# A change to a kernel

A Trainium2 kernel in Tile for eight cores. Each change is traced through the code before it is run; then its result is given, and at the end why.

## The inputs

From the reference program:

~~~python
kernel_name = 'mk_adj_preln_d4_adj_r2_0ffb12'
~~~

The reference program's inputs, by name, type and shape, before any split over the cores:

~~~text
x: bfloat16 [8, 2048, 128]
adj: bfloat16 [2048, 2048]
L0_gnn_W: bfloat16 [128, 128]
L1_gnn_W: bfloat16 [128, 128]
L1_gnn_a: bfloat16 [256, 1]
L2_gnn_Wg0: bfloat16 [128, 128]
L2_gnn_bg0: bfloat16 [128]
L2_gnn_Wg1: bfloat16 [128, 128]
L2_gnn_bg1: bfloat16 [128]
L2_gnn_Wih: bfloat16 [4, 512, 128]
L2_gnn_Whh: bfloat16 [4, 512, 128]
L2_gnn_bih: bfloat16 [4, 512]
L2_gnn_bhh: bfloat16 [4, 512]
L3_gnn_W1: bfloat16 [256, 128]
L3_gnn_b1: bfloat16 [256]
L3_gnn_g1: bfloat16 [256]
L3_gnn_be1: bfloat16 [256]
L3_gnn_W2: bfloat16 [128, 256]
L3_gnn_b2: bfloat16 [128]
L3_gnn_g2: bfloat16 [128]
L3_gnn_be2: bfloat16 [128]
~~~

## The kernel

This version passes the check below.

~~~python
import concourse.bass as bass
from concourse import masks, mybir
from concourse.libnrt import PhysicalAddress, get_dma_mask_from_physical, logical_to_physical_core_id
BF = mybir.dt.bfloat16
F32 = mybir.dt.float32
ALU = mybir.AluOpType
ACT = mybir.ActivationFunctionType
AX = mybir.AxisListType.X
GRP = [list(range(8))]
EPS = 1e-5
def input_shard_spec():
    return {"x": (("core_a", "core_b", "hbm"), None, None)}
def kernel(tc, ins, outs):
    nc = tc.nc
    V, S_, G_, PE, SY = nc.vector, nc.scalar, nc.gpsimd, nc.tensor, nc.sync
    out = outs[0]
    adj = ins["adj"]
    pid = nc.sync.partition_id()
    with (
        tc.sbuf_pool(name="const", bufs=1) as C,
        tc.sbuf_pool(name="work", bufs=1) as W,
        tc.psum_pool(name="ps", bufs=1) as PS,
    ):
        E1 = tc.sbuf_pool(name="early", bufs=1)
        X = E1.__enter__()
        class Ring:
            def __init__(self, banks):
                self.b, self.i = banks, 0
            def __call__(self, shape, dt, name="rb"):
                k = self.b[self.i % len(self.b)]
                self.i += 1
                return PS.tile(shape, dt, name=name, tag=f"b{k}")
        def bank(i, shape=(128, 512), dt=F32, name="bk"):
            return PS.tile(list(shape), dt, name=name, tag=f"b{i}")
        idn = C.tile([128, 128], BF, name="idn")
        masks.make_identity(nc, idn[:])
        ones = C.tile([128, 128], BF, name="ones")
        V.memset(ones[:], 1.0)
        zeros = C.tile([128, 512], BF, name="zeros")
        V.memset(zeros[:], 0.0)
        mhalf = C.tile([128, 16], F32, name="mhalf")
        V.memset(mhalf[:], -0.5)
        def zstart(ps_ap):
            PE.matmul(ps_ap, lhsT=zeros[:, 0:128], rhs=zeros[:, 0:ps_ap.shape[-1]], start=True, stop=False, skip_group_check=True)
        def after(a, b):
            tc.add_manual_dep(a.ins, b.ins.name, mybir.DependencyInfo(mybir.DependencyClass.NoSync, mybir.DependencyReason.DATA), reason="issue order")
        def throttle(a, b):
            tc.add_manual_dep(a.ins, b.ins.name, mybir.DependencyInfo(mybir.DependencyClass.Sync, mybir.DependencyReason.DATA), reason="few loads in flight")
        SM = X.tile([128, 16, 2048], BF, name="SM")
        AT = C.tile([128, 16, 2048], BF, name="AT")
        xin = X.tile([128, 16, 129], BF, name="xin", tag="xin")
        off = pid * 256
        asl, acol = [], []
        for t in range(2):
            a = X.tile([128, 2048], BF, name=f"asl{t}", tag="pt", bufs=2)
            SY.dma_start(out=a[:], in_=adj[bass.ds(off + t * 128, 128), :])
            asl.append(a)
        for t in range(2):
            a = X.tile([128, 8, 256], BF, name=f"acol{t}", tag="ptp", bufs=2)
            SY.dma_start(out=a[:], in_=adj[t * 1024:(t + 1) * 1024, bass.ds(off, 256)].rearrange("(t p) m -> p t m", p=128))
            acol.append(a)
        w0 = C.tile([128, 128], BF, name="w0")
        w1e = C.tile([128, 130], BF, name="w1e")
        wg0 = C.tile([128, 128], BF, name="wg0")
        wg1 = C.tile([128, 128], BF, name="wg1")
        l3w1 = W.tile([128, 2, 128], BF, name="l3w1")
        l3w2 = W.tile([128, 2, 128], BF, name="l3w2")
        rows = W.tile([64, 128], BF, name="rows")
        V.memset(rows[:], 0.0)
        bgr = C.tile([1, 2, 128], BF, name="bgr")
        bg0b = C.tile([128, 128], BF, name="bg0b")
        dgb = C.tile([128, 16, 1], BF, name="dgb")
        rowlist = [("L1_gnn_a", 2), ("L2_gnn_bg0", 1), ("L2_gnn_bg1", 1), ("L3_gnn_g1", 2), ("L3_gnn_be1", 2),
                   ("L3_gnn_g2", 1), ("L3_gnn_be2", 1), ("L2_gnn_bih", 16), ("L2_gnn_bhh", 16)]
        rpos, r = {}, 0
        small = [(w1e[:, 0:128], ins["L1_gnn_W"][:, :])]
        for nm, n in rowlist:
            src = ins[nm]
            src = src.rearrange("a b -> (a b)") if len(src.shape) == 2 else src[:]
            small.append((rows[r:r + n, :], src.rearrange("(r c) -> r c", c=128)))
            rpos[nm] = r
            r += n
        small += [
            (l3w1[:], ins["L3_gnn_W1"].rearrange("(b q) d -> q b d", q=128)),
            (l3w2[:], ins["L3_gnn_W2"].rearrange("q (b h) -> q b h", b=2)),
            (wg0[:], ins["L2_gnn_Wg0"][:, :]), (wg1[:], ins["L2_gnn_Wg1"][:, :]),
            (bg0b[:], ins["L2_gnn_bg0"][:].unsqueeze(0).to_broadcast([128, 128])),
            (bgr[:, 1, :], ins["L2_gnn_bg1"][:].unsqueeze(0)),
            (dgb[:], bass.AP(adj.tensor if hasattr(adj, "tensor") else adj, 0, [[2049, 128], [2049 * 128, 16], [1, 1]]))]
        S_.dma_start(out=xin[:, :, 0:128], in_=ins["x"][0].rearrange("(t p) f -> p t f", p=128))
        S_.dma_start(out=w0[:], in_=ins["L0_gnn_W"][:, :])
        fly = []
        for k in range(16):
            d = SY.dma_start(out=SM[:, k, :], in_=adj[k * 128:(k + 1) * 128, :])
            if 3 <= k < 9:
                throttle(d, fly[k - 3])
            fly.append(d)
            if k >= 8:
                for d, s in small[(k - 8) * 2:(k - 8) * 2 + 2]:
                    SY.dma_start(out=d, in_=s)
        for d, s in small[16:]:
            SY.dma_start(out=d, in_=s)
        tp = Ring([4, 5, 6, 7])
        dpk = W.tile([128, 2, 4], F32, name="dpk")
        for t in range(2):
            rj = W.tile([128, 2048], BF, name="rj", tag="h")
            S_.activation(rj[:], asl[t][:], ACT.Copy, accum_out=dpk[:, t, 2:3])
        pcs = bank(0, [128, 2], name="pcs")
        for t in range(2):
            for j in range(16):
                PE.matmul(pcs[:, t:t + 1], lhsT=acol[j // 8][:, j % 8, t * 128:(t + 1) * 128], rhs=ones[:, 0:1], start=(j == 0), stop=(j == 15), skip_group_check=True)
        V.tensor_copy(dpk[:, :, 3], pcs[:])
        for t in range(2):
            for hf in range(2):
                p = tp([128, 1024], BF)
                for j in range(8):
                    PE.transpose(p[:, j * 128:(j + 1) * 128], acol[hf][:, j, t * 128:(t + 1) * 128], idn[:])
                ssl = W.tile([128, 1024], BF, name="ssl", tag="zc", bufs=3)
                V.tensor_tensor(ssl[:], p[:], asl[t][:, hf * 1024:(hf + 1) * 1024], ALU.add)
                S_.activation(ssl[:], ssl[:], ACT.Relu, accum_out=dpk[:, t, hf:hf + 1])
        ds = W.tile([128, 2], F32, name="ds")
        e0 = W.tile([128, 2], F32, name="e0")
        pk = W.tile([128, 2, 3], F32, name="pk")
        V.tensor_copy(pk[:, :, 1:3], dpk[:, :, 2:4])
        V.tensor_tensor(ds[:], dpk[:, :, 0], dpk[:, :, 1], ALU.add)
        V.tensor_scalar(e0[:], ds[:], 0.0, 2.0, ALU.is_equal, ALU.mult)
        V.scalar_tensor_tensor(ds[:], ds[:], 1.0, e0[:], ALU.mult, ALU.add)
        V.tensor_scalar(ds[:], ds[:], 0.5, None, ALU.mult)
        G_.tensor_tensor(pk[:, :, 0], ds[:], mhalf[:, 0:2], ALU.pow)
        dd = W.tile([128, 16, 3], F32, name="dd")
        with tc.collective(replica_groups=GRP, shared_outs=[dd[:]], sems=1) as cc:
            (recv,) = cc.sems
            n = cc.remote_dma_broadcast_einops(dd[:].rearrange("p (r t) k -> p r (t k)", r=8), pk[:].rearrange("p t k -> p (t k)"), remote_sem=recv, repeat="R p f -> S p R f")
            got_dd = cc.wait_inc(recv, n, acquire=[dd[:]])
        q = C.tile([128, 16], F32, name="q")
        iq = C.tile([128, 16], F32, name="iq")
        nhq = C.tile([128, 16], F32, name="nhq")
        V.tensor_copy(q[:], dd[:, :, 0])
        V.reciprocal(iq[:], q[:])
        V.tensor_scalar(nhq[:], q[:], -0.5, None, ALU.mult)
        xt = C.tile([128, 16, 128], F32, name="xt")
        def ln_stats(src, ts, rs=None):
            nt = len(ts)
            st = W.tile([128, 4, 6], F32, name="st", tag="st", bufs=2)
            mv = W.tile([128, 4, 2], F32, name="mv", tag="mv", bufs=4)
            if rs is None:
                rs = W.tile([128, 4], F32, name="rs", tag="rs", bufs=4)
            for u, t in enumerate(ts):
                V.bn_stats(st[:, u, :], src[:, t, :])
                V.bn_aggr(mv[:, u, :], st[:, u, :])
            V.tensor_scalar(rs[:, 0:nt], mv[:, 0:nt, 1], EPS, None, ALU.add)
            G_.tensor_tensor(rs[:, 0:nt], rs[:, 0:nt], mhalf[:, 0:nt], ALU.pow)
            return mv, rs
        def ln_nb(mv, rs, nt):
            nb = W.tile([128, 4], F32, name="nb", tag="nb", bufs=4)
            V.tensor_scalar(nb[:, 0:nt], mv[:, 0:nt, 0], -1.0, None, ALU.mult)
            G_.tensor_tensor(nb[:, 0:nt], nb[:, 0:nt], rs[:, 0:nt], ALU.mult)
            return nb
        C4 = [list(range(c * 4, c * 4 + 4)) for c in range(4)]
        h = W.tile([128, 16, 128], BF, name="h", tag="h")
        hw = W.tile([128, 16, 129], BF, name="hw", tag="hb")
        rs0 = W.tile([128, 16], F32, name="rs0")
        xb = Ring([1, 2, 3])
        for c in range(4):
            mv, rs = ln_stats(xin[:, :, 0:128], C4[c], rs0[:, c * 4:c * 4 + 4])
            p = xb([128, 512], BF)
            for u, t in enumerate(C4[c]):
                V.tensor_scalar(h[:, t, :], xin[:, t, 0:128], mv[:, u, 0:1], 0.0, ALU.subtract, ALU.max)
                PE.transpose(p[:, u * 128:(u + 1) * 128], h[:, t, :], idn[:])
            hT = W.tile([128, 512], BF, name="hT", tag="zc", bufs=3)
            V.tensor_copy(hT[:], p[:])
            p = xb([128, 4, 128], F32)
            for u, t in enumerate(C4[c]):
                PE.matmul(p[:, u, :], lhsT=hT[:, u * 128:(u + 1) * 128], rhs=w0[:], start=True, stop=True)
            S_.activation(hw[:, c * 4:c * 4 + 4, 0:128], p[:], ACT.Copy)
        hq = W.tile([128, 16, 128], BF, name="hq", tag="h")
        hd = X.tile([128, 16, 128], BF, name="hd", tag="Gr")
        V.tensor_tensor(nhq[:], nhq[:], rs0[:], ALU.mult)
        V.tensor_tensor(iq[:], iq[:], rs0[:], ALU.mult)
        for t in range(16):
            V.tensor_scalar(hq[:, t, :], hw[:, t, 0:128], nhq[:, t:t + 1], None, ALU.mult)
        acc = [bank(i, name="acc") for i in range(4)]
        for c in range(4):
            zstart(acc[c][:])
        def r3(ap):
            return ap.rearrange("p (j c) -> p j c", c=128)
        def mask_step(k):
            kc = slice(k * 128, (k + 1) * 128)
            V.tensor_scalar(SM[:, 0:k + 1, kc], AT[:, 0:k + 1, kc], 0.0, None, ALU.not_equal)
            if k:
                V.tensor_scalar(SM[:, k, 0:k * 128], AT[:, k, 0:k * 128], 0.0, None, ALU.not_equal)
        cols = C.tile([128, 64], F32, name="cols")
        flag = C.tile([1, 1], mybir.dt.int32, name="flag")
        colsb = C.tile([128, 2], BF, name="colsb")
        w1T = C.tile([128, 256], BF, name="w1T")
        w2T = C.tile([128, 2, 128], BF, name="w2T")
        wT = W.tile([128, 128], BF, name="wT")
        lb = C.tile([128, 16], F32, name="lb")
        wa1 = W.tile([128, 1], F32, name="wa1")
        wa1b = C.tile([128, 128], BF, name="wa1b")
        def weight_prep():
            p = tp([128, 1024], BF)
            for j in range(2):
                PE.transpose(p[:, j * 128:(j + 1) * 128], l3w1[:, j, :], idn[:])
                PE.transpose(p[:, 256 + j * 128:256 + (j + 1) * 128], l3w2[:, j, :], idn[:])
            PE.transpose(p[:, 512:640], w1e[:, 0:128], idn[:])
            PE.transpose(p[:, 640:704], rows[:], idn[0:64, 0:64])
            V.tensor_copy(wT[:], p[:, 512:640])
            V.tensor_copy(cols[:], p[:, 640:704])
            V.tensor_copy(colsb[:], p[:, 640:642])
            V.tensor_copy(w1T[:], p[:, 0:256])
            V.tensor_copy(w2T[:], p[:, 256:512].rearrange("p (b c) -> p b c", b=2))
            a0, a1 = rpos["L2_gnn_bih"], rpos["L2_gnn_bhh"]
            V.tensor_tensor(lb[:], cols[:, a0:a0 + 16], cols[:, a1:a1 + 16], ALU.add)
            p = tp([128, 2], F32)
            PE.matmul(p[:], lhsT=wT[:], rhs=colsb[:], start=True, stop=True)
            V.tensor_copy(w1e[:, 128:129], p[:, 1:2])
            V.tensor_copy(w1e[:, 129:130], p[:, 0:1])
            V.tensor_copy(wa1[:], p[:, 0:1])
            V.tensor_scalar(wa1b[:], ones[:], wa1[:, 0:1], None, ALU.mult)
            wsq = W.tile([128, 2], BF, name="wsq")
            V.tensor_tensor(wsq[:], w1e[:, 128:130], w1e[:, 128:130], ALU.mult)
            p = tp([1, 2], F32)
            PE.matmul(p[:], lhsT=ones[:, 0:1], rhs=wsq[:], start=True, stop=True)
            fl = W.tile([1, 2], F32, name="fl")
            V.tensor_scalar(fl[:], p[:], 9.0, None, ALU.is_gt)
            V.tensor_tensor(flag[:], fl[:, 0:1], fl[:, 1:2], ALU.max)
        POOLK = (2, 3, 4, 5, 6, 7, 8, 9, 10, 11, 12, 13)
        def row_part(k):
            sv = SM[:, k, 0:k * 128]
            V.tensor_scalar(sv, sv, 0.0, None, ALU.max)
            for j in range(k):
                PE.matmul(acc[j // 4][:, (j % 4) * 128:(j % 4) * 128 + 128], lhsT=SM[:, k, j * 128:(j + 1) * 128], rhs=hq[:, k, :], start=False, stop=False, skip_group_check=True)
        for k in range(16):
            kc = slice(k * 128, (k + 1) * 128)
            for hf in range(2):
                p = tp([128, 1024], BF)
                for j in range(8):
                    jj = hf * 8 + j
                    PE.transpose(p[:, j * 128:(j + 1) * 128], SM[:, k, jj * 128:(jj + 1) * 128], idn[:])
                S_.activation(AT[:, hf * 8:hf * 8 + 8, kc], r3(p[:]), ACT.Copy)
                n = min(8, k + 1 - hf * 8)
                if n > 0:
                    sv = SM[:, hf * 8:hf * 8 + n, kc]
                    V.tensor_tensor(sv, r3(p[:, 0:n * 128]), sv, ALU.add)
                    V.tensor_scalar(sv, sv, 0.0, None, ALU.max)
            ak = acc[k // 4][:, (k % 4) * 128:(k % 4) * 128 + 128]
            if k:
                sv = SM[:, k, 0:k * 128]
                ti = (G_ if k in POOLK else V).tensor_tensor(sv, sv, AT[:, k, 0:k * 128], ALU.add)
                if k == POOLK[0]:
                    after(ti, got_dd)
            if k > 1:
                row_part(k - 1)
            for j in range(k + 1):
                PE.matmul(ak, lhsT=SM[:, j, kc], rhs=hq[:, j, :], start=False, stop=False, skip_group_check=True)
            if k == 15:
                row_part(15)
            if k >= 5:
                mask_step(k - 5)
            if 6 <= k < 10:
                c = k - 6
                for t in C4[c]:
                    S_.activation(hd[:, t, :], hw[:, t, 0:128], ACT.Copy, scale=iq[:, t:t + 1])
                PE.matmul(acc[c][:], lhsT=idn[:], rhs=hd[:, c * 4:c * 4 + 4, :], start=False, stop=False, skip_group_check=True)
            if k == 11:
                weight_prep()
        x2 = C.tile([128, 16, 128], F32, name="x2")
        h = W.tile([128, 16, 128], BF, name="h", tag="h")
        Gr = X.tile([128, 2048], BF, name="Gr", tag="Gr")
        JORD = [0, 1, 2, 3, 4, 5, 6, 7, 8, 9, 10, 11, 12, 13, 14, 15]
        ATILES = (1, 5, 9)
        PTILES = (2, 6, 10, 14)
        whf = X.tile([128, len(ATILES), 129], BF, name="whf")
        s12 = W.tile([128, 16, 2], F32, name="s12")
        E2 = W.tile([128, 16], F32, name="E2")
        T2 = W.tile([128, 16], F32, name="T2")
        NT2 = W.tile([128, 16], F32, name="NT2")
        F2 = W.tile([128, 16], F32, name="F2")
        tpb = Ring([4, 5, 6, 7])
        lnv = {}
        def stage_a(c):
            r0 = W.tile([128, 4, 128], BF, name="r0", tag="r0", bufs=2)
            for u in range(4):
                t = c * 4 + u
                S_.activation(r0[:, u, :], acc[c][:, u * 128:(u + 1) * 128], ACT.Relu, scale=q[:, t:t + 1])
            (V if c == 0 else G_).tensor_tensor(xt[:, c * 4:c * 4 + 4, :], xin[:, c * 4:c * 4 + 4, 0:128], r0[:], ALU.add)
            mv, rs = ln_stats(xt, C4[c])
            lnv[c] = (mv, rs, ln_nb(mv, rs, 4))
        def stage_b(c):
            mv, rs, nb = lnv[c]
            p = tpb([128, 512], BF)
            for u, t in enumerate(C4[c]):
                if u % 2:
                    V.tensor_scalar(h[:, t, :], xt[:, t, :], mv[:, u, 0:1], rs[:, u:u + 1], ALU.subtract, ALU.mult)
                else:
                    S_.activation(h[:, t, :], xt[:, t, :], ACT.Relu, scale=rs[:, u:u + 1], bias=nb[:, u:u + 1])
                PE.transpose(p[:, u * 128:(u + 1) * 128], h[:, t, :], idn[:])
            hT = W.tile([128, 512], BF, name="hT", tag="zc", bufs=3)
            V.tensor_scalar(hT[:], p[:], 0.0, None, ALU.max)
            p = tpb([128, 512], F32)
            PE.matmul(p[:], lhsT=wa1b[:], rhs=hT[:], start=True, stop=True)
            S_.activation(Gr[:, c * 512:(c + 1) * 512], p[:], ACT.Exp, scale=0.8)
            pw = []
            for v in range(2):
                p = tpb([128, 2, 256], F32)
                pw.append(p)
                cv = slice(c * 4 + v * 2, c * 4 + v * 2 + 2)
                for u in range(2):
                    w = v * 2 + u
                    PE.matmul(p[:, u, 0:130], lhsT=hT[:, w * 128:(w + 1) * 128], rhs=w1e[:], start=True, stop=True)
                S_.activation(E2[:, cv], p[:, :, 128], ACT.Exp)
                S_.activation(T2[:, cv], p[:, :, 128], ACT.Exp, scale=-0.8)
                S_.activation(F2[:, cv], p[:, :, 128], ACT.Exp, scale=0.2)
            c4 = slice(c * 4, c * 4 + 4)
            V.tensor_copy(whx[:, c4, 128], E2[:, c4])
            for v in range(2):
                t0 = c * 4 + v * 2
                V.tensor_tensor(whx[:, t0:t0 + 2, 0:128], pw[v][:, :, 0:128], E2[:, t0:t0 + 2].unsqueeze(2).to_broadcast([128, 2, 128]), ALU.mult)
                for u in range(2):
                    t = t0 + u
                    if t in ATILES:
                        i = ATILES.index(t)
                        S_.activation(whf[:, i, 0:128], pw[v][:, u, 0:128], ACT.Copy, scale=F2[:, t:t + 1])
                        V.tensor_copy(whf[:, i, 128:129], F2[:, t:t + 1])
                V.tensor_copy(s12[:, t0:t0 + 2, :], pw[v][:, :, 128:130])
            V.tensor_scalar(NT2[:, c4], T2[:, c4], -1.0, None, ALU.mult)
        stage_a(0)
        mask_step(11)
        stage_a(1)
        whx = W.tile([128, 16, 129], BF, name="whx", tag="hb")
        stage_b(0)
        stage_a(2)
        mask_step(12)
        stage_b(1)
        stage_a(3)
        mask_step(13)
        stage_b(2)
        mask_step(14)
        stage_b(3)
        mask_step(15)
        att = [bank(i, [128, 387], name="att") for i in range(6)]
        aview = [att[t // 3][:, (t % 3) * 129:(t % 3) * 129 + 129] for t in range(16)]
        for b in range(6):
            zstart(att[b][:])
        pts = {}
        def prep(j):
            kind = "a" if j in ATILES else "p" if j in PTILES else "d"
            pt = X.tile([128, 2048], BF, name="pt" + kind, tag={"a": "pta", "p": "ptp", "d": "pt"}[kind], bufs=2)
            if kind == "a":
                S_.activation(pt[:], Gr[:], ACT.Relu, bias=NT2[:, j:j + 1])
            else:
                V.tensor_scalar(pt[:], Gr[:], T2[:, j:j + 1], None, ALU.max)
            if kind == "p":
                G_.tensor_tensor(pt[:], pt[:], SM[:, j, :], ALU.mult)
            pts[j] = pt
        def finish_(j):
            pt = pts.pop(j)
            if j in ATILES:
                for t in range(16):
                    PE.matmul(aview[t], lhsT=SM[:, j, t * 128:(t + 1) * 128], rhs=whf[:, ATILES.index(j), :], start=False, stop=False, skip_group_check=True)
            if j not in PTILES:
                V.tensor_tensor(pt[:], pt[:], SM[:, j, :], ALU.mult)
            for t in range(16):
                PE.matmul(aview[t], lhsT=pt[:, t * 128:(t + 1) * 128], rhs=whx[:, j, :], start=False, stop=False, skip_group_check=True)
        large = nc.values_load(flag[0:1, 0:1], min_val=0, max_val=1)
        order = [j for j in range(16)]
        early = [j for j in order if j in PTILES or j in ATILES]
        dts = [j for j in order if j not in early]
        prep(PTILES[0])
        prep(ATILES[0])
        done_p = done_a = 1
        for j in order:
            if j in dts:
                prep(j)
            if j in ATILES and done_a < len(ATILES):
                prep(ATILES[done_a])
                done_a += 1
            if j == PTILES[done_p - 1] - 1 and done_p < len(PTILES):
                prep(PTILES[done_p])
                done_p += 1
            finish_(j)
        dinv = C.tile([128, 16], F32, name="dinv")
        V.tensor_tensor(dinv[:], dd[:, :, 1], dd[:, :, 2], ALU.add)
        V.scalar_tensor_tensor(dinv[:], dinv[:], 1.0, dgb[:, :, 0], ALU.add, ALU.subtract)
        G_.tensor_tensor(dinv[:], dinv[:], mhalf[:], ALU.pow)
        E1.__exit__(None, None, None)
        with tc.If(large > 0):
            F_ = tc.sbuf_pool(name="exact", bufs=1, reuse_waits="tile")
            F = F_.__enter__()
            ab = F.tile([128, 2, 128], BF, name="ab")
            SY.dma_start(out=ab[:], in_=bass.AP(ins["L1_gnn_a"].tensor if hasattr(ins["L1_gnn_a"], "tensor") else ins["L1_gnn_a"], 0, [[0, 128], [128, 2], [1, 128]]))
            Wh = F.tile([128, 16, 128], BF, name="Wh")
            sx = F.tile([128, 2, 16], F32, name="sx")
            s2p = F.tile([128, 3, 16], BF, name="s2p")
            res = F.tile([128, 16], F32, name="res")
            s2B = F.tile([128, 2048], F32, name="s2B")
            fr = Ring([6, 7])
            with tc.For_i(0, 16) as t:
                hf = F.tile([128, 128], BF, name="hf", bufs=2)
                V.tensor_scalar(hf[:], h[:, bass.ds(t, 1), :].rearrange("p a f -> p (a f)"), 0.0, None, ALU.max)
                p = fr([128, 128], BF)
                PE.transpose(p[:], hf[:], idn[:])
                hfT = F.tile([128, 128], BF, name="hfT", bufs=2)
                V.tensor_copy(hfT[:], p[:])
                p = fr([128, 128], F32)
                PE.matmul(p[:], lhsT=hfT[:], rhs=w1e[:, 0:128], start=True, stop=True)
                V.tensor_copy(Wh[:, bass.ds(t, 1), :].rearrange("p a f -> p (a f)"), p[:])
                for i in range(2):
                    wj = F.tile([128, 128], F32, name="wj", bufs=2)
                    V.tensor_tensor(wj[:], p[:], ab[:, i, :], ALU.mult)
                    V.tensor_reduce(sx[:, i, bass.ds(t, 1)], wj[:], AX, ALU.add)
            V.tensor_copy(res[:], sx[:, 1, :])
            for i in range(3):
                V.tensor_copy(s2p[:, i, :], res[:])
                if i < 2:
                    V.tensor_tensor(res[:], res[:], s2p[:, i, :], ALU.subtract)
            for c in range(4):
                p = fr([128, 4, 128], F32)
                for u in range(4):
                    for i in range(3):
                        PE.matmul(p[:, u, :], lhsT=s2p[:, i, c * 4 + u:c * 4 + u + 1].to_broadcast([128, 128]), rhs=idn[:], start=(i == 0), stop=(i == 2))
                V.tensor_copy(s2B[:, c * 512:(c + 1) * 512], p[:].rearrange("p u f -> p (u f)"))
            with tc.For_i(0, 16) as t:
                ar = F.tile([128, 2048], BF, name="ar", bufs=2)
                SY.dma_start(out=ar[:], in_=adj[bass.ds(t * 128, 128), :])
                e1 = F.tile([128, 2048], F32, name="e1")
                e2 = F.tile([128, 2048], F32, name="e2")
                V.tensor_scalar(e1[:], s2B[:], sx[:, 0, bass.ds(t, 1)], None, ALU.add)
                V.tensor_scalar(e2[:], e1[:], 0.2, None, ALU.mult)
                V.tensor_tensor(e1[:], e1[:], e2[:], ALU.max)
                V.tensor_scalar(e2[:], ar[:], 0.0, -1e30, ALU.is_equal, ALU.mult)
                V.tensor_tensor(e1[:], e1[:], e2[:], ALU.add)
                mx = F.tile([128, 2], F32, name="mx")
                V.tensor_reduce(mx[:, 0:1], e1[:], AX, ALU.max)
                V.tensor_scalar(mx[:, 0:1], mx[:, 0:1], -1.0, None, ALU.mult)
                V.tensor_scalar(e1[:], e1[:], mx[:, 0:1], -100.0, ALU.add, ALU.max)
                ex = F.tile([128, 2048], BF, name="ex")
                S_.activation(ex[:], e1[:], ACT.Exp)
                V.tensor_scalar(ar[:], ar[:], 0.0, None, ALU.not_equal)
                V.tensor_tensor(ex[:], ex[:], ar[:], ALU.mult)
                V.tensor_reduce(mx[:, 1:2], ex[:], AX, ALU.add)
                V.reciprocal(mx[:, 1:2], mx[:, 1:2])
                exT = F.tile([128, 16, 128], BF, name="exT")
                for hf in range(2):
                    p = fr([128, 8, 128], BF, name="exp")
                    for j in range(8):
                        PE.transpose(p[:, j, :], ex[:, (hf * 8 + j) * 128:(hf * 8 + j + 1) * 128], idn[:])
                    V.tensor_copy(exT[:, hf * 8:hf * 8 + 8, :], p[:])
                p = fr([128, 128], F32)
                for j in range(16):
                    PE.matmul(p[:], lhsT=exT[:, j, :], rhs=Wh[:, j, :], start=(j == 0), stop=(j == 15))
                V.scalar_tensor_tensor(xt[:, bass.ds(t, 1), :].rearrange("p a f -> p (a f)"), p[:], mx[:, 1:2], xt[:, bass.ds(t, 1), :].rearrange("p a f -> p (a f)"), ALU.mult, ALU.add)
            for b in range(6):
                V.memset(att[b][:], 0.0)
                V.memset(att[b][:].rearrange("p (t k) -> p t k", k=129)[:, :, 128], 1.0)
            F_.__exit__(None, None, None)
        rd = W.tile([128, 16], F32, name="rd")
        for b in range(6):
            n = min(3, 16 - b * 3)
            V.reciprocal(rd[:, b * 3:b * 3 + n], att[b][:].rearrange("p (t k) -> p t k", k=129)[:, 0:n, 128])
            for u in range(n):
                t = b * 3 + u
                if u == 2:
                    S_.activation(x2[:, t, :], aview[t][:, 0:128], ACT.Copy, scale=rd[:, t:t + 1])
                    G_.tensor_tensor(x2[:, t, :], x2[:, t, :], xt[:, t, :], ALU.add)
                else:
                    V.scalar_tensor_tensor(x2[:, t, :], aview[t][:, 0:128], rd[:, t:t + 1], xt[:, t, :], ALU.mult, ALU.add)
        E2_ = tc.sbuf_pool(name="late", bufs=1, reuse_waits="tile")
        L = E2_.__enter__()
        AB = [6, 7, 0, 1]
        rg = Ring([2, 3, 4, 5])
        rsb = W.tile([128, 16], BF, name="rsb")
        dinvb = W.tile([128, 16], BF, name="dinvb")
        rsB = L.tile([128, 2048], BF, name="rsB")
        dinvB = L.tile([128, 2048], BF, name="dinvB")
        V.tensor_copy(rsb[:], dd[:, :, 1])
        V.tensor_copy(dinvb[:], dinv[:])
        h = W.tile([128, 16, 128], BF, name="h", tag="h")
        for c in range(4):
            mv, rs = ln_stats(x2, C4[c])
            nb = ln_nb(mv, rs, 4)
            for u, t in enumerate(C4[c]):
                if u % 2:
                    V.tensor_scalar(h[:, t, :], x2[:, t, :], mv[:, u, 0:1], rs[:, u:u + 1], ALU.subtract, ALU.mult)
                    V.tensor_scalar(h[:, t, :], h[:, t, :], 0.0, None, ALU.max)
                else:
                    S_.activation(h[:, t, :], x2[:, t, :], ACT.Relu, scale=rs[:, u:u + 1], bias=nb[:, u:u + 1])
        wihT = L.tile([128, 2048], BF, name="wihT")
        whhT = L.tile([128, 2048], BF, name="whhT")
        wraw = []
        for nm in ("L2_gnn_Wih", "L2_gnn_Whh"):
            src = L.tile([128, 16, 128], BF, name="wraw", tag="wraw", bufs=2)
            SY.dma_start(out=src[:], in_=ins[nm].rearrange("p (g q) h -> q (p g) h", q=128))
            wraw.append(src)
        def lstm_w(i, hf):
            p = rg([128, 1024], BF)
            for j in range(8):
                PE.transpose(p[:, j * 128:(j + 1) * 128], wraw[i][:, hf * 8 + j, :], idn[:])
            S_.activation((wihT, whhT)[i][:, hf * 1024:(hf + 1) * 1024], p[:], ACT.Copy)
        def row_bc(dst, src, c, ring=rg):
            p = ring([128, 512], F32)
            for u in range(4):
                t = c * 4 + u
                PE.matmul(p[:, u * 128:(u + 1) * 128], lhsT=src[:, t:t + 1].to_broadcast([128, 128]), rhs=idn[:], start=True, stop=True)
            S_.activation(dst[:, c * 512:(c + 1) * 512], p[:], ACT.Copy)
        acc = [bank(i, name="acc") for i in AB]
        for m in range(16):
            for c in range(4):
                PE.matmul(acc[c][:], lhsT=h[:, m, :], rhs=AT[:, m, c * 512:(c + 1) * 512], start=(m == 0), stop=(m == 15))
            if 4 <= m < 8:
                row_bc(rsB, rsb, m - 4)
            if 8 <= m < 12:
                lstm_w((m - 8) // 2, m % 2)
        h1 = W.tile([128, 16, 128], BF, name="h1", tag="hb")
        for c in range(4):
            ag = W.tile([128, 512], BF, name="ag", tag="zc" if c % 2 else "r0", bufs=2 + c % 2)
            (S_.activation(ag[:], acc[c][:], ACT.Copy) if c % 2 == 0 else V.tensor_copy(ag[:], acc[c][:]))
            p = rg([128, 4, 128], F32)
            c4 = slice(c * 4, c * 4 + 4)
            for u in range(4):
                t = c * 4 + u
                PE.matmul(p[:, u, :], lhsT=ag[:, u * 128:(u + 1) * 128], rhs=wg0[:], start=True, stop=(c % 2 == 0))
                if c % 2:
                    PE.matmul(p[:, u, :], lhsT=rsB[0:1, t * 128:(t + 1) * 128], rhs=bg0b[0:1, :], start=False, stop=True)
                else:
                    V.scalar_tensor_tensor(h1[:, t, :], bg0b[:], dd[:, t, 1:2], p[:, u, :], ALU.mult, ALU.add)
            if c % 2:
                S_.activation(h1[:, c4, :], p[:], ACT.Relu)
            else:
                V.tensor_scalar(h1[:, c4, :], h1[:, c4, :], 0.0, None, ALU.max)
        hl = L.tile([128, 2048], BF, name="hl")
        LB = [2, 4, 1, 5]
        def l2b(c):
            cs = slice(c * 512, (c + 1) * 512)
            a = bank(LB[c], name="acc")
            for m in range(16):
                PE.matmul(a[:], lhsT=h1[:, m, :], rhs=AT[:, m, cs], start=(m == 0), stop=(m == 15))
            ag = W.tile([128, 512], BF, name="ag", tag="zc", bufs=3)
            V.tensor_copy(ag[:], a[:])
            p = bank(LB[c], name="pm")
            PE.matmul(p[:], lhsT=wg1[:], rhs=ag[:], start=True, stop=False)
            PE.matmul(p[:], lhsT=bgr[:, 1, :], rhs=rsB[0:1, cs], start=False, stop=True)
            V.tensor_scalar(hl[:, cs], p[:], 0.0, None, ALU.max)
        rings = [Ring([6, 7, 0]), Ring([2, 3]), Ring([4, 5])]
        def lstm(pp, lo, hi, half):
            nw = (hi - lo) // pp
            hv = hl[:, lo:lo + nw * pp].rearrange("p (w s) -> p w s", s=pp)
            cst = hprev = None
            for s in range(pp):
                yield s
                g = {}
                for gi in ((0, 2, 3) if s == 0 else (0, 2, 1, 3)):
                    p = rings[half]([128, 512], F32, name="lp")
                    wsl = slice((pp - 1) * 512 + gi * 128, (pp - 1) * 512 + gi * 128 + 128)
                    PE.matmul(p[:, 0:nw], lhsT=wihT[:, wsl], rhs=hv[:, :, s], start=True, stop=(s == 0))
                    if s:
                        PE.matmul(p[:, 0:nw], lhsT=whhT[:, wsl], rhs=hprev[:, 0:nw], start=False, stop=True)
                    gt = L.tile([128, 512], BF, name=f"g{gi}", tag=f"g{gi}{half}", bufs=2)
                    S_.activation(gt[:, 0:nw], p[:, 0:nw], ACT.Tanh if gi == 2 else ACT.Sigmoid,
                                  bias=lb[:, (pp - 1) * 4 + gi:(pp - 1) * 4 + gi + 1])
                    g[gi] = gt
                cn = L.tile([128, 512], BF, name="cn", tag=f"cn{half}", bufs=3)
                V.tensor_tensor(cn[:, 0:nw], g[0][:, 0:nw], g[2][:, 0:nw], ALU.mult)
                if s:
                    V.tensor_tensor(cst[:, 0:nw], cst[:, 0:nw], g[1][:, 0:nw], ALU.mult)
                    V.tensor_tensor(cn[:, 0:nw], cn[:, 0:nw], cst[:, 0:nw], ALU.add)
                cst = cn
                th = L.tile([128, 512], BF, name="th", tag=f"th{half}", bufs=2)
                S_.activation(th[:, 0:nw], cn[:, 0:nw], ACT.Tanh)
                if s == pp - 1:
                    V.tensor_tensor(hv[:, :, s], th[:, 0:nw], g[3][:, 0:nw], ALU.mult)
                else:
                    hprev = L.tile([128, 512], BF, name="hp", tag=f"hp{half}", bufs=2)
                    V.tensor_tensor(hprev[:, 0:nw], th[:, 0:nw], g[3][:, 0:nw], ALU.mult)
        def chain(parts, half):
            for a in parts:
                yield from lstm(*a, half)
        def weave(plan):
            items = []
            for gen, start, end, n in plan:
                items += [(start + (end - start) * i / n, len(items) + i, gen) for i in range(n + 1)]
            for _, _, gen in sorted(items, key=lambda x: x[:2]):
                next(gen, None)
        def jobs(fns):
            for f in fns:
                yield f()
        weave([
            (jobs([lambda c=c: l2b(c) for c in range(4)]), -4, 18, 4),
            (chain([(1, 0, 512), (1, 512, 768), (2, 0, 768), (3, 0, 768), (4, 0, 768)], 0), -1, 42, 11),
            (chain([(1, 768, 1024), (1, 1024, 1536), (2, 768, 1536), (3, 768, 1536), (4, 768, 1536)], 1), 8, 52, 11),
            (chain([(1, 1536, 2048), (2, 1536, 2048), (3, 1536, 2046), (4, 1536, 2048)], 2), 18.1, 60, 10),
            (jobs([lambda c=c: row_bc(dinvB, dinvb, c, rings[0]) for c in range(4)]), 42.1, 44, 4),
        ])
        rings[1] = Ring([3, 2])
        h = W.tile([128, 16, 128], BF, name="h", tag="h")
        acc = [bank(i, name="acc") for i in AB]
        groups = [[0, 1, 2], [3, 4, 5], [6, 7, 8], [9, 10, 11], [12, 13], [14, 15]]
        xr = [rings[1], Ring([2, 3, 4, 5])]
        for gi, ts in enumerate(groups):
            nt = len(ts)
            p = xr[0 if gi < 2 else 1]([128, 512], BF)
            for u, t in enumerate(ts):
                PE.transpose(p[:, u * 128:(u + 1) * 128], hl[:, t * 128:(t + 1) * 128], idn[:])
            tsl = slice(ts[0], ts[-1] + 1)
            V.tensor_tensor(x2[:, tsl, :], x2[:, tsl, :], p[:, 0:nt * 128].rearrange("p (u f) -> p u f", f=128), ALU.add)
            mv, rs = ln_stats(x2, ts)
            V.tensor_tensor(rs[:, 0:nt], rs[:, 0:nt], dinv[:, tsl], ALU.mult)
            nb = ln_nb(mv, rs, nt)
            for u, t in enumerate(ts):
                if gi < 2 or u == 1:
                    V.tensor_scalar(h[:, t, :], x2[:, t, :], mv[:, u, 0:1], rs[:, u:u + 1], ALU.subtract, ALU.mult)
                    V.tensor_scalar(h[:, t, :], h[:, t, :], 0.0, None, ALU.max)
                else:
                    S_.activation(h[:, t, :], x2[:, t, :], ACT.Relu, scale=rs[:, u:u + 1], bias=nb[:, u:u + 1])
            if gi < 5:
                for m in ts:
                    for c in range(4):
                        PE.matmul(acc[c][:], lhsT=h[:, m, :], rhs=AT[:, m, c * 512:(c + 1) * 512], start=(m == 0), stop=False, skip_group_check=True)
        z = L.tile([128, 2, 2048], BF, name="z")
        st1 = W.tile([128, 2, 4, 6], F32, name="st1")
        for c in range(4):
            cs = slice(c * 512, (c + 1) * 512)
            for m in range(14, 16):
                PE.matmul(acc[c][:], lhsT=h[:, m, :], rhs=AT[:, m, cs], start=False, stop=False, skip_group_check=True)
            for u in range(4):
                PE.matmul(acc[c][:, u * 128:(u + 1) * 128], lhsT=h[:, c * 4 + u, :], rhs=idn[:], start=False, stop=True, skip_group_check=True)
            ag = W.tile([128, 512], BF, name="ag", tag="zc", bufs=3)
            V.tensor_tensor(ag[:], acc[c][:], dinvB[:, cs], ALU.mult)
            for b in range(2):
                p = rg([128, 512], F32)
                PE.matmul(p[:], lhsT=w1T[:, b * 128:(b + 1) * 128], rhs=ag[:], start=True, stop=True)
                V.bn_stats(st1[:, b, c, :], p[:])
                S_.activation(z[:, b, cs], p[:], ACT.Copy)
        x3b = W.tile([128, 16, 128], BF, name="x3b", tag="hb")
        x3T = L.tile([128, 2048], BF, name="x3T")
        for c in range(4):
            G_.tensor_copy(x3b[:, c * 4:c * 4 + 4, :], x2[:, c * 4:c * 4 + 4, :])
            p = rg([128, 512], BF)
            for u in range(4):
                PE.transpose(p[:, u * 128:(u + 1) * 128], x3b[:, c * 4 + u, :], idn[:])
            S_.activation(x3T[:, c * 512:(c + 1) * 512], p[:], ACT.Copy)
        def bn_scale(st, nb_, gname, bname, uid):
            ev = W.tile([128, 8, nb_ * 24], F32, name=f"ev{uid}")
            with tc.collective(replica_groups=GRP, shared_outs=[ev[:]], sems=1) as cc:
                (recv,) = cc.sems
                n = cc.remote_dma_broadcast_einops(ev[:], st[:].rearrange("p b c k -> p (b c k)"), remote_sem=recv, repeat="R p f -> S p R f")
                cc.wait_inc(recv, n, acquire=[ev[:]])
            m2 = W.tile([128, nb_, 2], F32, name=f"m2{uid}")
            e2 = W.tile([128, nb_, 192], F32, name=f"e2{uid}")
            sc = W.tile([128, nb_], F32, name=f"sc{uid}")
            bi = W.tile([128, nb_], F32, name=f"bi{uid}")
            for b in range(nb_):
                V.tensor_copy(e2[:, b, :].rearrange("p (r k) -> p r k", r=8), ev[:, :, b * 24:(b + 1) * 24])
                V.bn_aggr(m2[:, b, :], e2[:, b, :])
            V.tensor_scalar(sc[:], m2[:, :, 1], EPS, None, ALU.add)
            G_.tensor_tensor(sc[:], sc[:], mhalf[:, 0:nb_], ALU.pow)
            g0, b0 = rpos[gname], rpos[bname]
            V.tensor_tensor(sc[:], sc[:], cols[:, g0:g0 + nb_], ALU.mult)
            V.tensor_tensor(bi[:], m2[:, :, 0], sc[:], ALU.mult)
            V.tensor_tensor(bi[:], cols[:, b0:b0 + nb_], bi[:], ALU.subtract)
            return sc, bi
        sc1, bi1 = bn_scale(st1, 2, "L3_gnn_g1", "L3_gnn_be1", "a")
        hz = L.tile([128, 2, 2048], BF, name="hz")
        st2 = W.tile([128, 1, 4, 6], F32, name="st2")
        for c in range(4):
            cs = slice(c * 512, (c + 1) * 512)
            o2 = bank(AB[c], name="o2")
            for b in range(2):
                if b == 0:
                    S_.activation(hz[:, b, cs], z[:, b, cs], ACT.Relu, scale=sc1[:, b:b + 1], bias=bi1[:, b:b + 1])
                else:
                    V.tensor_scalar(hz[:, b, cs], z[:, b, cs], sc1[:, b:b + 1], bi1[:, b:b + 1], ALU.mult, ALU.add)
                    V.tensor_scalar(hz[:, b, cs], hz[:, b, cs], 0.0, None, ALU.max)
                PE.matmul(o2[:], lhsT=w2T[:, b, :], rhs=hz[:, b, cs], start=(b == 0), stop=(b == 1))
            V.bn_stats(st2[:, 0, c, :], o2[:])
        ob = L.tile([128, 16, 128], BF, name="ob")
        x3v = x3T[:].rearrange("f (p t) -> f t p", t=16)
        hzv = hz[:].rearrange("f b (p t) -> f b t p", t=16)
        fin = [rg([128, 4, 128], F32, name="fin") for c in range(4)]
        for c in range(4):
            zstart(fin[c][:].rearrange("p u f -> p (u f)"))
            for u in range(4):
                PE.matmul(fin[c][:, u, :], lhsT=x3v[:, c * 4 + u, :], rhs=idn[:], start=False, stop=False, skip_group_check=True)
        sc2, bi2 = bn_scale(st2, 1, "L3_gnn_g2", "L3_gnn_be2", "b")
        dsc = W.tile([128, 128], BF, name="dsc")
        dbi = W.tile([128, 128], BF, name="dbi")
        w2s = W.tile([128, 2, 128], BF, name="w2s")
        V.tensor_scalar(dsc[:], idn[:], sc2[:, 0:1], None, ALU.mult)
        p = bank(6, [128, 128], name="scb")
        PE.matmul(p[:], lhsT=ones[:], rhs=dsc[:], start=True, stop=True)
        V.tensor_scalar(dbi[:], idn[:], bi2[:, 0:1], None, ALU.mult)
        for b in range(2):
            V.tensor_tensor(w2s[:, b, :], w2T[:, b, :], p[:], ALU.mult)
        for c in range(4):
            for u in range(4):
                PE.matmul(fin[c][:, u, :], lhsT=ones[:], rhs=dbi[:], start=False, stop=False, skip_group_check=True)
        for c in range(4):
            for u in range(4):
                for b in range(2):
                    PE.matmul(fin[c][:, u, :], lhsT=hzv[:, b, c * 4 + u, :], rhs=w2s[:, b, :], start=False, stop=True, skip_group_check=True)
            if c % 2:
                S_.activation(ob[:, c * 4:c * 4 + 4, :], fin[c][:], ACT.Copy)
            else:
                V.tensor_copy(ob[:, c * 4:c * 4 + 4, :], fin[c][:])
        obf = ob[:].rearrange("p t f -> p (t f)")
        halves = [AT[:, 0:4, :].rearrange("p a (b c) -> p (a b) c", c=1024), AT[:, 4:8, :].rearrange("p a (b c) -> p (a b) c", c=1024)]
        def route(src, node, rank):
            home = src - src % 8
            a = logical_to_physical_core_id(home + rank, node, trn_type="TRN2")
            b = logical_to_physical_core_id(home, node, trn_type="TRN2")
            return PhysicalAddress.from_phys(b), get_dma_mask_from_physical(a, b)
        with tc.collective(replica_groups=GRP, shared_outs=[halves[0], halves[1]], sems=2) as cc:
            for arm in tc.SwitchCoreId([mybir.EngineType.Pool]):
                rank = arm.logical % 8
                if rank:
                    to, mask = route(arm.logical, arm.node_id_4, rank)
                    for hf in range(2):
                        cc.remote_dma(halves[hf][:, rank, :], obf[:, hf * 1024:(hf + 1) * 1024], remote_sem=cc.sems[hf],
                                      pid=to.pnc, routing_id=to.rid, dma_engine_mask=mask)
                else:
                    cc.wait_entry_barrier(synchronizes=[halves[0], halves[1]])
                    n = sum(bin(route(arm.logical, arm.node_id_4, r)[1]).count("1") for r in range(1, 8))
                    for hf in range(2):
                        cc.wait_inc(cc.sems[hf], n, acquire=[halves[hf]])
        for hf in range(2):
            for b in range(8):
                src = halves[hf][:, b, :] if b else obf[:, hf * 1024:(hf + 1) * 1024]
                (SY if b % 2 else S_).dma_start(out=out[b].rearrange("(p t) f -> p (t f)", p=128)[:, hf * 1024:(hf + 1) * 1024], in_=src)
        E2_.__exit__(None, None, None)
~~~

## The check

Each version is built for the chip and then run in the instruction-level simulator with its race detector on. The run must end, and the outputs must be finite and agree with the reference within bounds. A version can fail by a data race, a semaphore race, a deadlock, NaN or inf, wrong values, a read of memory that it has not written, or a refusal by the build. The simulator fills memory that was never written with NaN and refuses most reads of bytes that still belong to an earlier tile. Tile gives a tile its slot at its first write; tiles of one tag take their slots in the order in which the code first writes them, while other ready work may be reordered; a deadlock over slots is found when the kernel is built.

## Change 1, to the kernel above

~~~diff
--- before.py
+++ after.py
@@ -226,9 +226,21 @@
             V.tensor_scalar(fl[:], p[:], 9.0, None, ALU.is_gt)
             V.tensor_tensor(flag[:], fl[:, 0:1], fl[:, 1:2], ALU.max)
         POOLK = (2, 3, 4, 5, 6, 7, 8, 9, 10, 11, 12, 13)
+        PEK = (14, 15)
+        def row_add(k):
+            sv = SM[:, k, 0:k * 128]
+            if k not in PEK:
+                return (G_ if k in POOLK else V).tensor_tensor(sv, sv, AT[:, k, 0:k * 128], ALU.add)
+            for lo in range(0, k * 128, 512):
+                w = min(512, k * 128 - lo)
+                p = tp([128, 512], F32)
+                PE.matmul(p[:, 0:w], lhsT=idn[:], rhs=AT[:, k, lo:lo + w], start=True, stop=False)
+                PE.matmul(p[:, 0:w], lhsT=idn[:], rhs=SM[:, k, lo:lo + w], start=False, stop=True)
+                S_.activation(SM[:, k, lo:lo + w], p[:, 0:w], ACT.Relu)
         def row_part(k):
             sv = SM[:, k, 0:k * 128]
-            V.tensor_scalar(sv, sv, 0.0, None, ALU.max)
+            if k not in PEK:
+                V.tensor_scalar(sv, sv, 0.0, None, ALU.max)
             for j in range(k):
                 PE.matmul(acc[j // 4][:, (j % 4) * 128:(j % 4) * 128 + 128], lhsT=SM[:, k, j * 128:(j + 1) * 128], rhs=hq[:, k, :], start=False, stop=False, skip_group_check=True)
         for k in range(16):
@@ -246,8 +258,7 @@
                     V.tensor_scalar(sv, sv, 0.0, None, ALU.max)
             ak = acc[k // 4][:, (k % 4) * 128:(k % 4) * 128 + 128]
             if k:
-                sv = SM[:, k, 0:k * 128]
-                ti = (G_ if k in POOLK else V).tensor_tensor(sv, sv, AT[:, k, 0:k * 128], ALU.add)
+                ti = row_add(k)
                 if k == POOLK[0]:
                     after(ti, got_dd)
             if k > 1:
@@ -272,7 +283,6 @@
         ATILES = (1, 5, 9)
         PTILES = (2, 6, 10, 14)
         whf = X.tile([128, len(ATILES), 129], BF, name="whf")
-        s12 = W.tile([128, 16, 2], F32, name="s12")
         E2 = W.tile([128, 16], F32, name="E2")
         T2 = W.tile([128, 16], F32, name="T2")
         NT2 = W.tile([128, 16], F32, name="NT2")
@@ -287,24 +297,27 @@
             (V if c == 0 else G_).tensor_tensor(xt[:, c * 4:c * 4 + 4, :], xin[:, c * 4:c * 4 + 4, 0:128], r0[:], ALU.add)
             mv, rs = ln_stats(xt, C4[c])
             lnv[c] = (mv, rs, ln_nb(mv, rs, 4))
-        def stage_b(c):
+        hts, pws = {}, {}
+        def stage_b1(c):
             mv, rs, nb = lnv[c]
             p = tpb([128, 512], BF)
             for u, t in enumerate(C4[c]):
-                if u % 2:
+                if u == 0:
                     V.tensor_scalar(h[:, t, :], xt[:, t, :], mv[:, u, 0:1], rs[:, u:u + 1], ALU.subtract, ALU.mult)
                 else:
                     S_.activation(h[:, t, :], xt[:, t, :], ACT.Relu, scale=rs[:, u:u + 1], bias=nb[:, u:u + 1])
                 PE.transpose(p[:, u * 128:(u + 1) * 128], h[:, t, :], idn[:])
+            hts[c] = p
+        def stage_b2(c):
             hT = W.tile([128, 512], BF, name="hT", tag="zc", bufs=3)
-            V.tensor_scalar(hT[:], p[:], 0.0, None, ALU.max)
+            V.tensor_scalar(hT[:], hts[c][:], 0.0, None, ALU.max)
             p = tpb([128, 512], F32)
             PE.matmul(p[:], lhsT=wa1b[:], rhs=hT[:], start=True, stop=True)
             S_.activation(Gr[:, c * 512:(c + 1) * 512], p[:], ACT.Exp, scale=0.8)
-            pw = []
+            pws[c] = []
             for v in range(2):
                 p = tpb([128, 2, 256], F32)
-                pw.append(p)
+                pws[c].append(p)
                 cv = slice(c * 4 + v * 2, c * 4 + v * 2 + 2)
                 for u in range(2):
                     w = v * 2 + u
@@ -312,8 +325,9 @@
                 S_.activation(E2[:, cv], p[:, :, 128], ACT.Exp)
                 S_.activation(T2[:, cv], p[:, :, 128], ACT.Exp, scale=-0.8)
                 S_.activation(F2[:, cv], p[:, :, 128], ACT.Exp, scale=0.2)
+        def stage_b3(c):
+            pw = pws[c]
             c4 = slice(c * 4, c * 4 + 4)
-            V.tensor_copy(whx[:, c4, 128], E2[:, c4])
             for v in range(2):
                 t0 = c * 4 + v * 2
                 V.tensor_tensor(whx[:, t0:t0 + 2, 0:128], pw[v][:, :, 0:128], E2[:, t0:t0 + 2].unsqueeze(2).to_broadcast([128, 2, 128]), ALU.mult)
@@ -322,22 +336,30 @@
                     if t in ATILES:
                         i = ATILES.index(t)
                         S_.activation(whf[:, i, 0:128], pw[v][:, u, 0:128], ACT.Copy, scale=F2[:, t:t + 1])
-                        V.tensor_copy(whf[:, i, 128:129], F2[:, t:t + 1])
-                V.tensor_copy(s12[:, t0:t0 + 2, :], pw[v][:, :, 128:130])
+                        G_.tensor_copy(whf[:, i, 128:129], F2[:, t:t + 1])
+            G_.tensor_copy(whx[:, c4, 128], E2[:, c4])
             V.tensor_scalar(NT2[:, c4], T2[:, c4], -1.0, None, ALU.mult)
         stage_a(0)
+        stage_a(1)
         mask_step(11)
-        stage_a(1)
         whx = W.tile([128, 16, 129], BF, name="whx", tag="hb")
-        stage_b(0)
+        stage_b1(0)
         stage_a(2)
+        stage_b2(0)
+        stage_b1(1)
+        stage_a(3)
+        stage_b3(0)
+        stage_b2(1)
+        stage_b1(2)
         mask_step(12)
-        stage_b(1)
-        stage_a(3)
+        stage_b3(1)
+        stage_b2(2)
+        stage_b1(3)
         mask_step(13)
-        stage_b(2)
+        stage_b3(2)
+        stage_b2(3)
         mask_step(14)
-        stage_b(3)
+        stage_b3(3)
         mask_step(15)
         att = [bank(i, [128, 387], name="att") for i in range(6)]
         aview = [att[t // 3][:, (t % 3) * 129:(t % 3) * 129 + 129] for t in range(16)]
@@ -596,7 +618,7 @@
         h = W.tile([128, 16, 128], BF, name="h", tag="h")
         acc = [bank(i, name="acc") for i in AB]
         groups = [[0, 1, 2], [3, 4, 5], [6, 7, 8], [9, 10, 11], [12, 13], [14, 15]]
-        xr = [rings[1], Ring([2, 3, 4, 5])]
+        xr = [Ring([1]), Ring([2, 3, 4, 5])]
         for gi, ts in enumerate(groups):
             nt = len(ts)
             p = xr[0 if gi < 2 else 1]([128, 512], BF)
~~~

### Trace

1. Inventory of the diff, in its order.
   - Hunk 1: new `PEK = (14, 15)` and `row_add`. For k of 14 and 15, the SM+AT sum moves to two identity matmuls in `tp` tiles (tags b4 to b7) and a ScalarE `ACT.Relu` back into SM. `row_part` skips its VectorE max for those k.
   - Hunk 2: the k loop calls `row_add(k)`.
   - Hunk 3: `s12` goes.
   - Hunks 4 to 6: `stage_b` becomes `stage_b1`, `stage_b2`, `stage_b3`, with `hts` and `pws` holding PSUM tiles of `tpb` (tags b4 to b7). Only u == 0 normalises on VectorE. Two small copies move to GpSimd, and the stages and `mask_step` calls are reordered.
   - Hunk 7: `xr[0]` changes from `rings[1]` (banks 3, 2) to `Ring([1])`, tag b1.

2. `row_add`, shapes. For k = 14 the row is 1792 wide, so lo is 0, 512, 1024, 1536 and w is 512, 512, 512, 256. For k = 15 it is 1920, and the last w is 384. A [128, 512] F32 tile is 2048 bytes, one bank. Operands are bf16 in SBUF and the output is PSUM, which TensorE may write. The first matmul has `start=True`, the second adds to the same columns, and no other group opens in that tile.

3. Are the bytes of AT[:, 14, 0:1792] written by then? `S_.activation(AT[:, hf * 8:hf * 8 + 8, kc], ...)` at trip j fills AT[:, all 16, block j]. After trips 0 to 13, blocks 0 to 13 of row 14 exist, which covers 1792 columns. The raw SM row 14 comes from the load; the symmetric add of the current trip touches only column block kc of SM, and `mask_step(9)` at k = 14 comes later and touches rows up to 9. Both operands are therefore present and unmasked.

4. Does `row_part` still see rectified values? At k = 15, `row_part(14)` reads SM[:, 14, ...], which `ACT.Relu` wrote at k = 14. `row_part(15)` follows `row_add(15)`. `ti` is None for PEK, but `after(ti, got_dd)` runs only at k == 2, where `row_add` returns the GpSimd instruction. The sum is held in fp32 and rounded once to bf16, which matches the former rounding.

5. `tp` slots at k = 14: two transpose tiles, then four sum tiles, each read by ScalarE (and VectorE for transposes) before the ring comes round four tiles later. No handle is read after a successor of its tag is written.

6. `s12` has only its tile call and its one copy as uses, both removed; the exact branch builds `sx` and `s2p` for itself.

7. Stage split, tags. `tpb` starts at bank 4. In code order: b1(0) takes b4; b2(0) takes b5 for the Exp, then b6 and b7 for `pws[0]`; b1(1) takes b4; b3(0) reads b6 and b7; b2(1) takes b5, b6, b7; b1(2) takes b4; b3(1) reads; b2(2) takes b5, b6, b7; b1(3) takes b4; b3(2) reads; b2(3); b3(3). Could a held tile be overtaken? `hts[0]` is read in b2(0) before b1(1) writes b4, and b3(c) always precedes b2(c+1). The four-tile period keeps the banks aligned, so each tile's last reader stands before its successor's first writer.

8. Rings of SBUF slots: mv, rs and nb have bufs=4, and stage_a is called four times, so `lnv[0..3]` can all live. hT of tag zc has bufs=3 and is read only inside b2. `whx` takes the hb slot at its first write in b3(0), when hw's last readers (the `hd` activations at k = 6 to 9) stand earlier. `h` takes its slot after the hq matmuls of the k loop.

9. New operands: `G_.tensor_copy(whx[:, c4, 128], E2[:, c4])` and `G_.tensor_copy(whf[...], F2[...])` touch only SBUF; the Trainium skill's PSUM page bars GpSimd from PSUM, which neither uses. Column 128 is disjoint from the VectorE write of 0:128. E2 and F2 are written in b2(c), before b3(c).

10. u = 1 and 3 now go through `ACT.Relu` with bias `nb`, giving rectified h; the later `V.tensor_scalar(hT[:], hts[c][:], 0.0, ...)` and the exact branch's max are idempotent. Values are unchanged apart from rounding.

11. `xr[0]`: which banks do the accumulators hold? `AB = [6, 7, 0, 1]` and `acc = [bank(i, name="acc") for i in AB]`, so `acc[3]` has tag b1 in pool `ps` with bufs=1, hence one slot. Formerly `rings[1] = Ring([3, 2])`, disjoint from AB. Now the transpose tile shares b1 with `acc[3]`.

12. Trip gi = 0: `p = xr[0](...)` has tag b1 and is first written by the transposes of tiles 0 to 2. The last user of b1 before it, `l2b(2)` through `LB[2] = 1`, is done by then. VectorE reads p into x2, h[0..2] follow, and p is released. Next, `if gi < 5` runs with m = 0: `PE.matmul(acc[3][:], ..., start=(m == 0), ...)` is `acc[3]`'s first write, so `acc[3]` takes the only b1 slot. This first trip works.

13. Trip gi = 1: the condition `xr[0 if gi < 2 else 1]` again selects `Ring([1])`, a fresh tile of tag b1. Its first write is `PE.transpose(p[:, ...], hl[:, 3 * 128:...], idn[:])`. That write needs the slot, so it needs `acc[3]` released after all its accessors. The accessors of `acc[3]` include the matmuls for m = 3, 4, 5 in this same trip, those up to m = 15, and finally `V.tensor_tensor(ag[:], acc[c][:], dinvB[:, cs], ALU.mult)` at c = 3.

14. Can those accessors run first? The m = 3 matmul reads h[:, 3, :], written from x2[:, 3, :] and its statistics, and x2[:, 3:6] is updated by `V.tensor_tensor(x2[:, tsl, :], x2[:, tsl, :], p[...], ALU.add)` from the very p that waits. The cycle is p(gi=1) → release of `acc[3]` → matmul m = 3 → h[3] → x2[3] → p(gi=1).

15. Could reordering avoid it? Within tag b1 the first writes go in code order: p(0), `acc[3]`, p(1). Even if p(1) went before `acc[3]`, that order is not allowed. Trips gi = 2 to 5 use banks 2 to 5 and would not matter.

16. Weighing: steps 2 to 10 leave no fault. Step 14 gives a cycle that holds on every schedule, since the tag has one slot and both ends depend on one another. The scheduler should find it when the kernel is built, before any value is computed. The forecast is a deadlock over slot b1.

Verdict before the run: it deadlocks (chance of passing: 2 in 100).

### Result

The version deadlocked.

~~~text
concourse.bass_interp.DeadlockException: Deadlock detected!
Tile rb_3204 (needed by I-3205, InstMatmult from kernel.py::626) is waiting for a slot of tag 'b1' of pool 'ps' (bufs=1); all of that tag's slots are held by acc_3165.
If the tiles on a line above must be live at the same time, raise bufs= for their tag or give some of them another tag.
Core 0, ins I-3206, InstMatmult from kernel.py::626 deadlocked waiting for instruction I-3205, InstMatmult from kernel.py::626 to start in instruction I-3206
Core 0, ins I-3207, InstMatmult from kernel.py::626 deadlocked waiting for instruction I-3205, InstMatmult from kernel.py::626 to start in instruction I-3207
Core 0, ins I-3208, InstTensorTensor from kernel.py::628 deadlocked waiting for instruction I-3205, InstMatmult from kernel.py::626 to complete in instruction I-3208
Core 0, ins I-3208, InstTensorTensor from kernel.py::628 deadlocked waiting for instruction I-3206, InstMatmult from kernel.py::626 to complete in instruction I-3208
Core 0, ins I-3212, InstBNStats from kernel.py::149 deadlocked waiting for instruction I-3208, InstTensorTensor from kernel.py::628 to complete in instruction I-3212
Core 0, ins I-3213, InstBNStatsAggregate from kernel.py::150 deadlocked waiting for instruction I-3212, InstBNStats from kernel.py::149 to complete in instruction I-3213
Core 0, ins I-3214, InstBNStats from kernel.py::149 deadlocked waiting for instruction I-3208, InstTensorTensor from kernel.py::628 to complete in instruction I-3214
Core 0, ins I-3215, InstBNStatsAggregate from kernel.py::150 deadlocked wait
~~~

## Trying a fix

Steps 13 and 14 found this. `rb_3204` is the gi = 1 tile `p`, `acc_3165` is `acc[3]` of tag b1, I-3205 its first transpose, and I-3208 the x2 addition. Only the `xr` line set this off; it needs banks outside `AB`, which `rings[1]` supplies.

~~~diff
--- before.py
+++ after.py
@@ -619,5 +619,5 @@
         acc = [bank(i, name="acc") for i in AB]
         groups = [[0, 1, 2], [3, 4, 5], [6, 7, 8], [9, 10, 11], [12, 13], [14, 15]]
-        xr = [Ring([1]), Ring([2, 3, 4, 5])]
+        xr = [rings[1], Ring([2, 3, 4, 5])]
         for gi, ts in enumerate(groups):
             nt = len(ts)
~~~

With `rings[1] = Ring([3, 2])` the first two transpose tiles take b3 and b2, while `AB` holds b6, b7, b0 and b1, so no tile waits for an accumulator. The line is then that of the passing kernel, with no added space. The remaining risk is a fault that the build stop hid, in `row_add` or the split stages. Steps 2 to 10 hold on a recount of their banks and slots, so a pass is likely. Chance of passing: 93 in 100.

The patched version passed the check.

The pass confirms that moving the first two transpose tiles off b1 removes the deadlock and that the rest of the change meets the check; the patched version was not run on a chip. It cures the fault but gives up the change's use of bank 1 there. "it needs banks outside `AB`" is too wide: group 0's tile could keep b1, so moving group 1's alone is another place, untried.

## Why change 1 failed

A tag with one slot passes to its next tile only after the last access to the present one. A tile that stays open over several trips therefore cannot share the tag with a tile that feeds it in between. The rule comes from the message and the one-slot tags in the code. Before the change, `Ring([3, 2])` kept both tiles on banks that no accumulator holds.

On a chip. The build stops while the instructions are being ordered, so no program exists and nothing reaches a chip.

The trace in hindsight. The deciding steps are 13 and 14, and they hold: the message names the same tag, the same holder and the same transpose.

Step 15 leans on first writes of one tag following code order, a rule given in the check. The result settles the doubt it raised: no reordering escaped.

To carry over. When a PSUM ring is moved to another bank tag with one slot, list the accumulators that stay open across the ring's later trips, and check that none has that tag while the ring's next tile feeds it.
